# A change to a kernel

A Trainium2 kernel in raw Bass. Each change is traced through the code before it is run; then its result is given, and at the end why.

## The inputs

The reference program's inputs, by name, type and shape:

~~~text
x: float32 [32, 64, 512]
ctx_1024: float32 [32, 1601, 512]
L0_xattn_w_sim: float32 [1536]
L0_xattn_b_sim: float32 [1]
L0_xattn_W_qv: float32 [2048, 512]
L0_xattn_b_qv: float32 [512]
L0_attn_decay: float32 [512]
L0_attn_Wr: float32 [512, 512]
L0_attn_br: float32 [512]
L0_attn_Wg: float32 [512, 512]
L0_attn_bg: float32 [512]
L0_attn_Wo: float32 [512, 512]
L0_attn_bo: float32 [512]
L0_attn_ln_w: float32 [512]
L0_attn_ln_b: float32 [512]
L0_ffn_gate_w: float32 [8, 512]
L0_ffn_gate_up_proj: float32 [8, 512, 1024]
L0_ffn_down_proj: float32 [8, 512, 512]
~~~

## The kernel

This version passes the check below. Parts that the changes do not touch are left out, as marked.

~~~python
from contextlib import ExitStack
import concourse.bass as bass
from concourse import mybir
F32 = mybir.dt.float32
F32R = mybir.dt.float32r
BF16 = mybir.dt.bfloat16
I32 = mybir.dt.int32
U32 = mybir.dt.uint32
ALU = mybir.AluOpType
ACT = mybir.ActivationFunctionType
AX = mybir.AxisListType
P = 128
# ... lines 13 to 15 left out
        self.B, self.L, self.D = x.shape
# ... lines 17 to 19 left out
        self.C = self.D // P
# ... lines 21 to 25 left out
def bcast_row(vec):
    return vec.rearrange("(o d) -> o d", o=1).to_broadcast([P, vec.shape[0]])
TWO = 6
TAIL_POS = 12
AV_ORDER = [*range(TWO, 13), *range(TWO)]
# ... lines 31 to 35 left out
Q = 32
QUADS = P // Q
def turn_order(front, back):
    bank = ([], [])
# ... lines 40 to 42 left out
    for q in range(len(AT_TILES) if front else 0):
# ... lines 44 to 55 left out
def later(p, n):
    return not isinstance(p, int) or p >= n
def cross_attention(nc, sh, ident, x, ctx, w_sim, b_sim, W_qv, b_qv, x1, x2, ahead):
    D, C, JT, JMAIN, JTAIL, PAIRS = sh.D, sh.C, sh.JT, sh.JMAIN, sh.JTAIL, sh.PAIRS
    ONE = JT - TWO
    DB = D // Q
    sems = []
    with ExitStack() as stack:
        def sb(name, shape, dt=F32):
            return stack.enter_context(nc.sbuf_tensor(name, shape, dt))
        def sem(name):
            sems.append(nc.alloc_semaphore(name=name))
# ... lines 68 to 74 stand in the diff
        w12 = sb("w12", [P, 2 * C, D])
        x_sb = sb("x_sb", [P, D])
        xb = [sb(f"xb{s}", [P, D]) for s in range(2)]
        tok_rows = sb("tok_rows", [P, D])
        hcT = [sb(f"hcT{s}", [P, C, P]) for s in range(2)]
        probsT = sb("probsT", [P, JT, P])
        hqT = sb("hqT", [P, C, P])
        wb = sb("wb", [P, 2, 2, D])
# ... lines 83 to 91 stand in the diff
        ve = sb("ve", [P, 1])
        nmean = sb("nmean", [P, 1])
        rstd = sb("rstd", [P, 1])
        nr = sb("nr", [P, 1])
        mhalf = sb("mhalf", [P, 1])
        s1 = sb("s1", [P, 1])
        mx3 = sb("mx3", [P, 3])
# ... lines 99 to 107 left out
        rinv = sb("rinv", [1, 2])
        brow = sb("brow", [1, P])
        ones1 = sb("ones1", [1, P])
        hcb = sb("hcb", [P, C, 2])
        S = stack.enter_context(nc.psum_tensor("S", [P, 4, 512], F32))
        T = [stack.enter_context(nc.psum_tensor(f"T{s}", [P, 512], F32)) for s in range(2)]
        O = stack.enter_context(nc.psum_tensor("O", [P, 512], F32))
# ... lines 115 to 121 stand in the diff
        ctx_one_in = [sem(f"ctx_one_in{i}") for i in range(len(PARTS_ONE))]
        tail_zero = sem("tail_zero")
        turned = sem("turned")
        av_one = sem("av_one")
        x1_out = sem("x1_out")
        consts = sem("consts")
        stat_done = sem("stat_done")
        ln_ready = sem("ln_ready")
# ... lines 130 to 136 stand in the diff
        t_free = [sem(f"t_free{s}") for s in range(2)]
        qk_done = sem("qk_done")
        mx_done = sem("mx_done")
        nmx_ready = sem("nmx_ready")
        tcol_ready = sem("tcol_ready")
        exp_done = sem("exp_done")
        z_done = sem("z_done")
        rz_ready = sem("rz_ready")
        nrm_done = sem("nrm_done")
        erow_ready = sem("erow_ready")
        bsm_done = sem("bsm_done")
        brow_ready = sem("brow_ready")
        brow_full, hcb_step = sem("brow_full"), sem("hcb_step")
        hcb_done = sem("hcb_done")
        wb_step, wb_ready, wb_used = sem("wb_step"), sem("wb_ready"), sem("wb_used")
        av_done = sem("av_done")
# ... lines 153 to 158 stand in the diff
            return JTAIL if pos == TAIL_POS else P
        def context(s, b, pos):
            if pos < TWO:
                return ctx_two[s][b], pos
            return ctx_one[b], pos - TWO
        def part_dmas(i):
            return 2 * (2 if PARTS_ONE[i][2] else 1)
        def bodies(eng, body):
            body(-1, 0, "first", 1)
            body(0, 0, "full", 2)
            with eng.Fori(0, (PAIRS - 4) // 2) as i:
# ... lines 170 to 174 left out
        block = stack.enter_context(nc.Block())
        @block.sync
        def _(sp):
# ... lines 178 to 181 left out
            def load_two(s, pair):
                for b in range(2):
                    sp.dma_start(ctx_two[s][b][:, 0:TWO, :], rows_of(ctx[pair, b], 0, TWO)).then_inc(ctx_two_in[s], 16)
            def load_part(i, pair):
                t0, n, tail = PARTS_ONE[i]
                for b in range(2):
                    sp.dma_start(ctx_one[b][:, t0 - TWO:t0 - TWO + n, :], rows_of(ctx[pair, b], t0, n)).then_inc(ctx_one_in[i], 16)
                    if tail:
# ... lines 190 to 200 stand in the diff
            sp.wait_ge(tail_zero, 2)
            for i in range(len(PARTS_ONE)):
                load_part(i, 0)
            sp.wait_ge(hc_ready, 1)
            sp.wait_ge(xb_ready, 1)
            load_x(1)
            w_rows = W_qv.rearrange("(k p) e -> p k e", p=P)
            sp.dma_start(w12[:], w_rows[:, C:3 * C, :]).then_inc(w12_in, 16)
            sp.dma_start(w0[:], w_rows[:, 0:C, :]).then_inc(wqv_in, 16)
            sp.dma_start(w3[:], w_rows[:, 3 * C:4 * C, :]).then_inc(wqv_in, 16)
            load_two(1, 1)
            def step(p, s, load, store):
# ... lines 213 to 218 stand in the diff
                    sp.dma_start(x1[prev], xb[1 - s][:]).then_inc(x1_out, 16)
                for i in range(len(PARTS_ONE)):
                    sp.wait_ge(av_one, len(PARTS_ONE) * p + i + 1)
                    load_part(i, nxt)
                if load:
                    sp.wait_ge(av_done, p + 1)
                    load_two(s, after)
                    sp.wait_ge(hc_ready, p + 2)
# ... lines 227 to 242 left out
        @block.gpsimd
        def _(pool):
# ... lines 245 to 251 left out
            def power(f):
                pool.wait_ge(ln_ready, 2 * f + 2)
                if later(f, 1):
                    pool.wait_ge(hc_ready, f)
# ... lines 256 to 258 left out
            def own_weights(p, c):
# ... lines 260 to 262 left out
                for b in range(2):
                    pool.tensor_tensor(wb[:, slot, b], w3[:, c], hcb[:, c, b, None].to_broadcast([P, D]), ALU.mult).then_inc(wb_step, 1)
# ... lines 265 to 267 left out
            def body(p, s, step, loads):
# ... lines 269 to 276 left out
                    if later(f, 2):
                        pool.wait_ge(x1_out, 16 * (f - 1))
                    pool.wait_ge(x_in, 16 * (f + 1))
                    pool.tensor_tensor(xb[1 - s if step != "first" else 0][:], x_sb[:], bqv_b[:], ALU.add).then_inc(xb_ready, 1)
                if step == "full":
                    own_weights(p, 2)
# ... lines 283 to 289 stand in the diff
        def _(pe):
            def fill(bank, name, p, step):
                pe.wait_ge(t_free[bank], turn(bank, name, p, step))
            def turn_tile(bank, name, src, p, step):
                fill(bank, name, p, step)
                for c in range(C):
                    last = pe.transpose(T[bank][:, c * P:(c + 1) * P], src[:, c * P:(c + 1) * P], ident[:])
                last.then_inc(t_full[bank], 1)
            def turn_probs(q, p, step):
# ... lines 299 to 302 left out
                for i in range(n):
                    pos = AV_ORDER[n0 + i]
                    rows = tile_rows(pos)
                    last = pe.transpose(T[bank][0:rows, i * P:(i + 1) * P], probs[:, pos * P:pos * P + rows], ident[:])
                last.then_inc(t_full[bank], 1)
            def turn_tokens(f):
                pe.wait_ge(hc_ready, f + 1)
                pe.wait_ge(exp_done, EXPS * f)
# ... lines 311 to 328 stand in the diff
                for c in chunks:
                    last = pe.matmul(Y[:], lhsT[:, c, :], w12[:, w + c, :], start=False, stop=(w > 0 and c == C - 1))
                return last
            def own_product(p, s, chunks):
                for c in chunks:
                    pe.wait_ge(wb_ready, 2 * (C * p + c + 1))
                    for b in range(2):
                        last = pe.matmul(Y[64 * b:64 * b + 64, :], hcT[s][:, c, 64 * b:64 * b + 64], wb[:, c % 2, b, :],
                                         start=c == 0, stop=False)
# ... lines 338 to 349 stand in the diff
                        pe.transpose(T[1][0:1, 0:P], tcol[:], ident[:]).then_inc(t_full[1], 1)
                    for b in range(2):
                        rows = tile_rows(pos)
                        src, i = context(s, b, pos)
                        last = pe.matmul(O[64 * b:64 * b + 64, :], probsT[0:rows, n, 64 * b:64 * b + 64],
                                         src[0:rows, i, :], start=(n == 0), stop=(n == JT - 1))
# ... lines 356 to 362 left out
            def body(p, s, step, loads):
                front, back = step != "last", step != "first"
                f, fs = p + 1, (1 - s) if back else 0
                half = C // 2
                if back:
                    values(p, s, step)
                    pe.wait_ge(hcb_step, p + 1)
                    own_product(p, s, (0,))
                    pe.wait_ge(hqh_ready, p + 1)
                    turn_tile(0, "hqh", tok_rows, p, step)
                    own_product(p, s, (1,))
                    if first(p):
                        pe.wait_ge(w12_in, 16)
# ... lines 376 to 388 stand in the diff
                    own_product(p, s, range(half, C))
                if front:
                    turn_probs(0, p, step)
                    turn_probs(1, p, step)
                if back:
                    product(f3, C, range(half, C)).then_inc(y_done, 1)
                if front:
                    turn_probs(2, p, step)
                    turn_probs(3, p, step)
                if loads is not None:
                    turn_tokens(f + 1)
            bodies(pe, body)
        def drain_probs(eng, copy, q, p, step):
            bank = (q + 1) % 2
            n0, n = AT_TILES[q]
            eng.wait_ge(av_done, p + 1)
            eng.wait_ge(t_full[bank], turn(bank, f"probs{q}", p, step) + 1)
            full = n - 1 if AV_ORDER[n0 + n - 1] == TAIL_POS else n
            last = copy(probsT[:, n0:n0 + full, :], T[bank][:, 0:full * P].rearrange("p (t i) -> p t i", i=P))
            if full < n:
                last = copy(probsT[0:JTAIL, n0 + full, :], T[bank][0:JTAIL, full * P:n * P])
            last.then_inc(t_free[bank], 1)
        @block.scalar
        def _(act):
            copy = nc.scalar.copy
            def norm(f):
                act.wait_ge(nr_ready, f + 1)
                act.activation(tok_rows[:], x_sb[:], ACT.Identity, scale=rstd[:, 0:1], bias=nr[:, 0:1]).then_inc(hc_ready, 1)
            def tokens(f, fs):
                act.wait_ge(hcT_full, f + 1)
# ... lines 419 to 430 stand in the diff
                if back:
                    act.wait_ge(t_free[1], turn(1, "trow", p, step) + 1)
# ... lines 433 to 444 stand in the diff
                    if front:
                        act.wait_ge(s1_ready, f + 1)
                    act.activation(tok_rows[:], O[:], ACT.Copy, scale=rz[:, 0:1]).then_inc(hqh_ready, 1)
# ... lines 448 to 459 stand in the diff
                        act.wait_ge(rz_ready, f)
                    S4 = S[:, :, 0:JT * Q].rearrange("p a (t r) -> p a t r", r=Q)
                    probs4 = probs.rearrange("p (t a r) -> p a t r", a=QUADS, r=Q)
                    def exp(i, a0, a1, pos, n, w):
                        act.activation(probs4[:, a0:a1, pos:pos + n, 0:w], S4[:, a0:a1, pos:pos + n, 0:w], ACT.Exp, bias=nmx[:, 0:1],
                                       accum_out=z4[:, i:i + 1]).then_inc(exp_done, 1)
                    full = JTAIL // Q
                    exp(0, 0, QUADS, TWO, TAIL_POS - TWO, Q)
                    exp(1, 0, full, TAIL_POS, 1, Q)
                    exp(2, full, full + 1, TAIL_POS, 1, JTAIL % Q)
                    exp(3, 0, QUADS, 0, TWO, Q)
                    drain_probs(act, copy, 1, p, step)
                    drain_probs(act, copy, 2, p, step)
# ... lines 473 to 489 stand in the diff
                    dve.wait_ge(hc_ready, f)
                dve.bn_stats(stats[:], x_sb[:])
                dve.drain()
                dve.bn_aggr(mv[:], stats[:]).then_inc(stat_done, 1)
                dve.wait_ge(stat_done, f + 1)
                dve.tensor_scalar(ve[:], mv[:, 1:2], LN_EPS, None, ALU.add).then_inc(ln_ready, 1)
# ... lines 496 to 499 left out
            def turn_tiles(pos, n, src, i, b):
                return dve.transpose(ctxT[:, pos:pos + n, b], src[:, i:i + n, :].rearrange("p t (k r) -> p t k r", r=Q))
            def turn_ahead(f, fs, loads, turns):
                if loads is not None:
                    dve.wait_ge(ctx_two_in[fs], 32 * loads)
                    if later(f, 1):
                        dve.wait_ge(qk_done, f)
                for u in turns:
                    turn_tiles(u // 2 * 2, 2, ctx_two[fs][u % 2], u // 2 * 2, u % 2)
            def turn_part(f, i):
                pos, n, tail = PARTS_ONE[i]
                dve.wait_ge(ctx_one_in[i], 16 * part_dmas(i) * (f + 1))
                for b in range(2):
                    last = turn_tiles(pos, n, ctx_one[b], pos - TWO, b)
                for b in range(2 if tail else 0):
                    last = dve.transpose(ctxT[0:96, JT - 1, b], ctx_one[b][0:96, ONE - 1, :].rearrange("p (k r) -> p k r", r=Q))
                last.then_inc(turned, 1)
            def row_max(f):
                full, end = JTAIL // Q, (JT - 1) * Q
                dve.wait_ge(qk_done, f + 1)
                dve.tensor_reduce(mx3[:, 0:1], S[:, 0:full, 0:end + Q], axis=AX.XY, op=ALU.max).then_inc(mx_done, 1)
                dve.tensor_reduce(mx3[:, 1:2], S[:, full:QUADS, 0:end], axis=AX.XY, op=ALU.max).then_inc(mx_done, 1)
                dve.tensor_reduce(mx3[:, 2:3], S[:, full, end:end + JTAIL % Q], axis=AX.X, op=ALU.max).then_inc(mx_done, 1)
# ... lines 523 to 526 left out
            def body(p, s, step, loads):
                front, back = step != "last", step != "first"
                f, fs = p + 1, (1 - s) if back else 0
                if front:
                    dve.wait_ge(hc_ready, f + 1)
                    dve.wait_ge(tcol_ready, f)
                    dve.tensor_tensor_reduce(out=f3[:].rearrange("p c i -> p (c i)"), in0=tok_rows[:], in1=w1_b[:], scale=1.0, scalar=0.0,
                                             op0=ALU.mult, op1=ALU.add, accum_out=s1[:]).then_inc(s1_ready, 1)
                if back:
# ... lines 536 to 540 left out
                    dve.tensor_tensor(erow[:].rearrange("o (b i) -> o b i", b=2), row,
                                      nrm[:, :, None].to_broadcast([1, 2, 64]), ALU.add).then_inc(t_free[1], 1)
                if back and front:
                    turn_ahead(f, fs, None, (3,))
                if back:
# ... lines 546 to 552 left out
                    dve.tensor_tensor(brow[:].rearrange("o (b i) -> o b i", b=2), e3,
                                      rinv[:, :, None].to_broadcast([1, 2, 64]), ALU.mult).then_inc(brow_ready, 1)
                if front and back:
                    turn_ahead(f, fs, None, (4,))
                if back:
                    dve.wait_ge(brow_full, p + 1)
                    if front:
                        dve.wait_ge(s1_ready, f + 1)
                    dve.tensor_tensor(f3[:], hcT[s][:], Y[:, None, 0:P].to_broadcast([P, C, P]),
# ... lines 562 to 566 left out
                if front and back:
                    turn_ahead(f, fs, None, (5,))
# ... lines 569 to 577 left out
                if front:
                    for i in range(len(PARTS_ONE)):
                        turn_part(f, i)
                if back and front:
                    second_factor(p, s, step)
                if loads is not None:
                    norm_stats(f + 1)
                if front:
# ... lines 586 to 588 left out
                    if loads is not None:
                        turn_ahead(f + 1, s if back else 1, loads, (0,))
                    drain_probs(dve, copy, 0, p, step)
# ... lines 592 to 596 left out
                    if loads is not None:
# ... lines 598 to 600 left out
            def second_factor(p, s, step):
                dve.wait_ge(hqT_ready, p + 1)
                dve.wait_ge(hcb_done, p + 1)
                dve.tensor_tensor(f3[:], hcT[s][:], T[0][:].rearrange("p (c i) -> p c i", c=C),
                                  ALU.mult).then_inc(t_free[0], 1)
            norm_stats(0)
            turn_ahead(0, 0, 1, range(TWO))
# ... lines 608 to 610 left out
def make_identity(nc, ident):
    with nc.semaphore("ident_zero") as ident_zero, nc.Block() as block:
        @block.gpsimd
        def _(pool):
            pool.memset(ident[:], 0.0).then_inc(ident_zero, 1)
            pool.wait_ge(ident_zero, 1)
            pool.affine_select(out=ident[:], in_=ident[:], compare_op=ALU.not_equal, fill=1.0, base=0,
                               pattern=[[-1, P]], channel_multiplier=1).then_inc(ident_zero, 1)
class RecurrenceWeights:
    def __init__(self, nc, sh, Wr, Wo, decay, ln_w, ln_b, bo, gate_w, stack):
        def sb(name, shape):
            return stack.enter_context(nc.sbuf_tensor(name, shape, F32))
# ... lines 623 to 626 left out
        self.transfers = [(rows[:], src.rearrange("(k p) d -> p k d", p=P)) for rows, src in ((self.Wr, Wr), (self.Wo, Wo))]
        self.transfers += [(rows[:], bcast_row(src)) for rows, src in ((self.ln_w, ln_w), (self.ln_b, ln_b), (self.bo, bo))]
        self.transfers += [(self.gate_w[:], gate_w)]
        self.transfers += [(self.decay[c * sh.B:(c + 1) * sh.B, :],
                            decay[c * P:(c + 1) * P].rearrange("(o d) -> o d", o=1).to_broadcast([sh.B, P])) for c in range(sh.C)]
# ... lines 632 to 641 left out
    def load(self, eng):
        for dst, src in self.transfers:
            eng.dma_start(dst, src).then_inc(self.loaded, 16)
class GatesAhead:
    def __init__(self, nc, sh, x1, Wg, x2, stack):
        self.tiles = 8
        self.wg_rows = x2[:, self.tiles:self.tiles + sh.C, :]
        self.x_in, self.w_in = (stack.enter_context(nc.semaphore(n)) for n in ("gates_x_in", "gates_w_in"))
        self.transfers = [(self.wg_rows, Wg.rearrange("(k p) d -> p k d", p=P), self.w_in),
                          (x2[:, 0:self.tiles, :], x1[0:self.tiles].rearrange("k p d -> p k d"), self.x_in)]
    def load(self, eng):
        for dst, src, done in self.transfers:
            eng.dma_start(dst, src).then_inc(done, 16)
def recurrence_gates(nc, sh, ident, x1, bg, br, decay, u_d, c_d, rw, rt, ahead):
    D, C, N = sh.D, sh.C, sh.N
    TILES = N // P
    with ExitStack() as stack:
        def sb(name, shape, dt=F32):
            return stack.enter_context(nc.sbuf_tensor(name, shape, dt))
        def sem(name):
            return stack.enter_context(nc.semaphore(name))
# ... lines 663 to 668 left out
        xt = rt.x2
# ... lines 670 to 685 left out
        MID, END = ahead.tiles, ahead.tiles + C
# ... lines 687 to 704 left out
        block = stack.enter_context(nc.Block())
        u_rows = u_d.rearrange("(c b) l e -> (b l) c e", c=C)
        c_rows = c_d.rearrange("(c b) l e -> (b l) c e", c=C)
        @block.sync
# ... lines 709 to 725 left out
        @block.gpsimd
# ... lines 727 to 768 left out
        @block.tensor
        def _(pe):
            pe.wait_ge(ahead.w_in, 16)
            for k in range(C):
                for c in range(C):
                    last = pe.transpose(WT[k][:, c * P:(c + 1) * P], wg_rows[:, k, c * P:(c + 1) * P], ident[:])
                last.then_inc(wT_full, 1)
            pe.wait_ge(wL_ready, C)
            def turn(k, s):
# ... lines 778 to 780 left out
                for c in range(C):
                    last = pe.transpose(T[s][:, c * P:(c + 1) * P], xn[s][:, c * P:(c + 1) * P], ident[:])
# ... lines 783 to 802 left out
            for n in range(C):
# ... lines 804 to 806 left out
                for c in range(C):
                    last = pe.transpose(T[n % 2][:, c * P:(c + 1) * P], rw.w_perm[n % 2][:, c, :], ident[:])
                last.then_inc(wr_full, 1)
        @block.scalar
        def _(act):
            for k in range(C):
                act.wait_ge(wT_full, k + 1)
                act.copy(wgH[:, :, k * P:(k + 1) * P], WT[k][:].rearrange("p (c e) -> p c e", c=C)).then_inc(wH_ready, 1)
            def norm(k, s):
# ... lines 816 to 821 left out
                act.activation(xn[s][:], tile, ACT.Identity, scale=rstd[s][:, 0:1], bias=nr[s][:, 0:1]).then_inc(xn_ready, 1)
            def drain(k, s):
# ... lines 824 to 826 left out
                act.copy(xnH[s][:], T[s][:].rearrange("p (c i) -> p c i", c=C)).then_inc(xnH_ready, 1)
# ... lines 828 to 852 left out
            for n in range(C):
                act.wait_ge(wr_full, n + 1)
                act.copy(rw.WrT[:, :, n * P:(n + 1) * P], T[n % 2][:].rearrange("p (c e) -> p c e", c=C)).then_inc(wr_ready, 1)
        @block.vector
        def _(dve):
# ... lines 858 to 877 left out
            def low_w(k):
                dve.wait_ge(wH_ready, k + 1)
                part = slice(k * P, (k + 1) * P)
# ... lines 881 to 899 left out
            def permute_wr(n):
# ... lines 901 to 903 left out
                dst, rows = rw.permuted(n, rw.Wr[:, n])
                dve.tensor_copy(dst, rows).then_inc(wr_permuted, 1)
# ... lines 906 to 933 left out
class Routing:
    def __init__(self, nc, sh, x2, stack):
        self.region = P + sh.N
        self.tiles = (2 * sh.N + sh.E * (P - 1)) // P
        self.spare = self.tiles - 2 * sh.N // P
        self.rows = sh.E * self.region + self.spare * P
        tiles, E = sh.N // P, sh.E
        def sb(name, shape, dt=F32):
            return stack.enter_context(nc.sbuf_tensor(name, shape, dt))
        self.x2 = x2
        self.ew = sb("ew", [P, tiles, E])
        self.rank = sb("rank", [P, tiles, E])
        self.places = sb("places", [P, tiles, 2])
# ... lines 947 to 949 left out
        self.row_i, self.slot_i, self.part_i = (sb(n, [P, self.tiles], I32) for n in ("row_i", "slot_i", "part_i"))
        self.te_i = sb("te_i", [P, E], I32)
        self.x_rows = nc.dram_tensor("routed_x", (self.rows, sh.D), F32, kind="Internal").ap()
        self.y_rows = nc.dram_tensor("routed_y", (self.tiles * P, sh.D), F32, kind="Internal").ap()
def recurrence(nc, sh, ident, x1, u_d, c_d, rw, rt, ex):
    D, C, E, B = sh.D, sh.C, sh.E, sh.B
# ... lines 956 to 959 left out
    with ExitStack() as stack:
        def sb(name, shape, dt=F32):
            return stack.enter_context(nc.sbuf_tensor(name, shape, dt))
        def sem(name):
            return stack.enter_context(nc.semaphore(name))
        def psum(name):
            return stack.enter_context(nc.psum_tensor(name, [P, 512], F32))
# ... lines 967 to 996 left out
        earlier = sb("earlier", [P, E, E])
# ... lines 998 to 1003 left out
        tile_no = sb("tile_no", [P, rt.tiles])
        tile_no_i = sb("tile_no_i", [P, rt.tiles], I32)
# ... lines 1006 to 1015 left out
        past = sb("past", [P, rt.tiles, E])
        hop = sb("hop", [P, rt.tiles, E])
        rowf = sb("rowf", [P, rt.tiles])
        ef = sb("ef", [P, rt.tiles])
        s3, s6 = sb("s3", [P, rt.tiles]), sb("s6", [P, rt.tiles])
        slotf = sb("slotf", [P, rt.tiles])
# ... lines 1022 to 1040 left out
        block = stack.enter_context(nc.Block())
# ... lines 1042 to 1048 left out
        def walk(eng, body):
# ... lines 1050 to 1053 left out
        def scattered(k, loads):
            return 32 * ((k - 4) // 2 if isinstance(k, int) else loads - 3)
        def idx(eng, k):
            return k if isinstance(k, int) else eng.snap(k)
        @block.sync
        def _(sp):
# ... lines 1060 to 1072 left out
            unwritten = [range(first_unwritten + i, rt.tiles, AHEAD) for i in range(AHEAD)]
# ... lines 1074 to 1098 left out
        @block.gpsimd
        def _(pool):
# ... lines 1101 to 1115 left out
            pool.iota(tile_no_i[:], pattern=[[1, rt.tiles]], base=0, channel_multiplier=0).then_inc(iotas, 1)
# ... lines 1117 to 1139 left out
            def add_bo(j, s, half, loads):
                cols = slice(half * D // 2, (half + 1) * D // 2)
                if half == 0:
                    pool.wait_ge(x_in[s], 16 * loads)
# ... lines 1144 to 1146 left out
            def body(k, n, scan, loads):
                s = n % 2
                bo_loads = (k + 1) // 2 if isinstance(k, int) else loads - 1 + s
# ... lines 1150 to 1160 left out
                for st in range(ST):
                    if not (st == 0 and first(k)):
                        t = ST * k + st
                        pool.wait_ge(h_ready, t)
                        if st == 0:
                            pool.wait_ge(uc_in[s], 32 * loads)
# ... lines 1167 to 1184 left out
        @block.tensor
        def _(pe):
            def turn_weight(n):
# ... lines 1188 to 1190 left out
                for c in range(C):
                    last = pe.transpose((Yb, XT)[n % 2][:, c * P:(c + 1) * P], w_perm[n % 2][:, c, :], ident[:])
                last.then_inc(wo_full, 1)
            def bo_product(c):
                pe.wait_ge(bo_step, c + 1)
                pe.matmul(Bo[:, c * P:(c + 1) * P], bo_col[:, c:c + 1].to_broadcast([P, P]), ident[:],
                          start=True, stop=True).then_inc(bo_full, 1)
            def turn_router():
                pe.wait_ge(rw.loaded, rw.all_loaded)
                for c in range(C):
                    last = pe.transpose(Lg[:, c * E:(c + 1) * E], gw[:, c * P:(c + 1) * P], ident[0:E, 0:E])
# ... lines 1202 to 1210 left out
            def logits(j, chunks):
# ... lines 1212 to 1217 left out
                for c in chunks:
                    last = pe.matmul(Lg[:, 0:B], xn3T[:, c, :], gwT[:, c, None, :].to_broadcast([P, B // E, E]),
# ... lines 1220 to 1231 left out
            def turn_y(j, s):
# ... lines 1233 to 1236 left out
                for c in range(C):
                    last = pe.transpose(Yb[:, c * P:(c + 1) * P], yT[s][:, c].rearrange("p t b -> p (t b)"), ident[:])
                last.then_inc(y_full, 1)
            def turn_xn3(j, n):
# ... lines 1241 to 1243 left out
                for c in range(C):
                    last = pe.transpose(XT[:, c * P:(c + 1) * P], xn3[n][:, c * P:(c + 1) * P], ident[:])
                last.then_inc(xn3_full, 1)
            def prefix(j):
# ... lines 1248 to 1250 left out
                pe.matmul(Rk[:, 0:P], tri[:], oh[:, None, :].to_broadcast([P, P // E, E]), start=True, stop=False)
                pe.matmul(Rk[:, 0:P], ones[:], rt.acc[:, None, :].to_broadcast([P, P // E, E]),
                          start=False, stop=True).then_inc(pfx_done, 1)
            def body(k, n, scan, loads):
# ... lines 1255 to 1283 left out
            pe.matmul(Rk[:, 0:P], ones[:], rt.acc[:, None, :].to_broadcast([P, P // E, E]), start=True, stop=True).then_inc(cnt_full, 1)
        @block.scalar
        def _(act):
            act.wait_ge(rw.loaded, rw.all_loaded)
            act.activation(df_h[:], dec_h[:], ACT.Sigmoid).then_inc(df_ready, 1)
            def take_wo(k):
                act.wait_ge(wo_full, k + 1)
                act.copy(WoT[:, :, k * P:(k + 1) * P],
                         (Yb, XT)[k % 2][:].rearrange("p (c e) -> p c e", c=C)).then_inc(wo_ready, 1)
            def take_router():
                act.wait_ge(router_full, 1)
                act.copy(gwT[:], Lg[:, 0:C * E].rearrange("p (c e) -> p c e", c=C)).then_inc(gwT_ready, 1)
            def take_xn3(j):
# ... lines 1297 to 1299 left out
                act.copy(xn3T[:], XT[:].rearrange("p (c i) -> p c i", c=C)).then_inc(xn3T_ready, 1)
            def exp(j):
                tile = rt.ew[:, idx(act, j), :]
                act.wait_ge(nmx_ready, j + 1)
                act.activation(tile, Lg[:, 0:E], ACT.Exp, bias=nmx[:, 0:1]).then_inc(ex_ready, 1)
            def norm3(k, n, loads):
                tile = rt.x2[:, idx(act, k - 2), :]
                act.wait_ge(rs3_ready, 2 * (k - 1))
                if has(k - 6):
                    act.wait_ge(x_scattered[n % 2], scattered(k, loads))
                act.activation(xn3[(n - 2) % RING][:], tile, ACT.Identity, scale=rs3[:, 0:1], bias=nr3[:, 0:1]).then_inc(xn3_ready, 1)
            def body(k, n, scan, loads):
# ... lines 1312 to 1320 left out
                if has(k - 2):
                    norm3(k, n, loads)
# ... lines 1323 to 1329 left out
        @block.vector
        def _(dve):
            def scale_bo(k):
                dve.tensor_tensor_reduce(out=w_scaled[:], in0=rw.Wo[:, k], in1=lnb_b[:], scale=1.0, scalar=0.0,
                                         op0=ALU.mult, op1=ALU.add, accum_out=bo_col[:, k:k + 1]).then_inc(bo_step, 1)
            def scale_wo(k):
                dve.wait_ge(bo_step, k + 1)
                dve.tensor_tensor_reduce(out=w_scaled[:], in0=rw.Wo[:, k], in1=lnw_b[:], scale=1.0, scalar=0.0,
# ... lines 1338 to 1354 left out
            def norm_stats(src, st, mv, ve, nm, done, ready, j):
# ... lines 1356 to 1360 left out
                if nm is not None:
# ... lines 1362 to 1367 left out
            def residual(j, s):
                tile = rt.x2[:, idx(dve, j), :]
# ... lines 1370 to 1373 left out
            def stats3(j):
                tile = rt.x2[:, idx(dve, j), :]
# ... lines 1376 to 1385 left out
            def compare_experts(j):
                n = TOP_OPS * j
                ew = rt.ew[:, idx(dve, j), :]
                other, this = ew[:, None, :].to_broadcast([P, E, E]), ew[:, :, None].to_broadcast([P, E, E])
# ... lines 1390 to 1398 left out
            def rank_experts(j):
# ... lines 1400 to 1404 left out
                dve.tensor_tensor(oh2[:], rank[:, None, :].to_broadcast([P, 2, E]),
                                  rt.second[:, :, None].to_broadcast([P, 2, E]), ALU.is_equal).then_inc(top_step, 1)
                dve.tensor_scalar(oh[:], rank, 2.0, None, ALU.is_lt).then_inc(top_step, 1)
            def row_places(k, n, loads):
# ... lines 1409 to 1415 left out
                dve.tensor_tensor(row2[:], oh2[:], row[:, None, :].to_broadcast([P, 2, E]), ALU.mult).then_inc(place_step, 1)
# ... lines 1417 to 1420 left out
                if has(k - 6):
                    dve.wait_ge(x_scattered[n % 2], scattered(k, loads))
                dve.tensor_copy(pl_i[n % 2][:], plf[:]).then_inc(places_ready, 1)
            def scan_step(k, s, st, loads):
                t = ST * k + st
                if st == 0:
                    dve.wait_ge(uc_in[s], 32 * loads)
# ... lines 1428 to 1437 left out
            def body(k, n, scan, loads):
                s = n % 2
                if scan:
                    scan_step(k, s, 0, loads)
# ... lines 1442 to 1448 left out
                if scan:
                    scan_step(k, s, 1, loads)
# ... lines 1451 to 1458 left out
                if scan:
                    scan_step(k, s, 2, loads)
# ... lines 1461 to 1468 left out
                if scan:
                    scan_step(k, s, 3, loads)
# ... lines 1471 to 1474 left out
                if has(k - 4):
                    row_places(k, n, loads)
# ... lines 1477 to 1490 left out
            then(dve.tensor_tensor(more[:], cnt[:, :, None].to_broadcast([P, E, TILES]),
                                   step_no[:, None, :].to_broadcast([P, E, TILES]), ALU.is_gt))
            then(dve.tensor_reduce(nt[:], more[:], axis=AX.X, op=ALU.add))
            then(dve.tensor_tensor(upto[:], low[:], nt[:, None, :].to_broadcast([P, E, E]), ALU.mult))
            then(dve.tensor_reduce(te[:], upto[:], axis=AX.X, op=ALU.add))
            then(dve.tensor_tensor(base[:], base[:], cnt[:], ALU.add),
                 dve.tensor_scalar(rt.te_i[:], te[:], 1.0, None, ALU.add),
                 dve.memset(rt.first_row[:, E:E + 1], float(E * rt.region - P * (rt.tiles - rt.spare))))
            then(dve.scalar_tensor_tensor(rt.first_row[:, 0:E], te[:], -float(P), base[:], ALU.mult, ALU.add))
            then(dve.tensor_tensor(jump[:], rt.first_row[:, 1:E + 1], rt.first_row[:, 0:E], ALU.subtract))
            then(dve.tensor_tensor(past[:], tile_no[:, :, None].to_broadcast([P, rt.tiles, E]),
                                   te[:, None, :].to_broadcast([P, rt.tiles, E]), ALU.is_ge))
            then(dve.tensor_tensor(hop[:], past[:], jump[:, None, :].to_broadcast([P, rt.tiles, E]), ALU.mult),
# ... lines 1504 to 1514 left out
class Experts:
# ... lines 1516 to 1524 left out
    def load(self, eng, e, part):
        s = e % self.SLOTS
        eng.dma_start(self.low[:, s, part].bitcast(F32), self.sources[part][e].rearrange("(c p) f -> p c f", p=P)
                      ).then_inc(self.w_in[s] if e < self.SLOTS else self.w_next[part], 16)
def experts(nc, sh, ident, ex, rt, out):
    D, C, E, F, SLOTS, PARTS = sh.D, sh.C, sh.E, ex.F, ex.SLOTS, ex.PARTS
    TOKEN_TILES, ST = sh.N // P, P // sh.B
# ... lines 1532 to 1534 left out
    TILES = rt.tiles
    assert TILES % 2 == 1
    with ExitStack() as stack:
        def sb(name, shape, dt=F32):
            return stack.enter_context(nc.sbuf_tensor(name, shape, dt))
        def sem(name):
            return stack.enter_context(nc.semaphore(name))
        def psum(name):
            return stack.enter_context(nc.psum_tensor(name, [P, 512], F32))
# ... lines 1544 to 1557 left out
        weight = [sb(f"c_weight{i}", [P, TOKEN_TILES]) for i in range(2)]
# ... lines 1559 to 1573 left out
        block = stack.enter_context(nc.Block())
        out_tiles = out.rearrange("b (k t) d -> k t b d", t=ST)
        def store_rows(eng, half):
            mine = range(POOLS + half, TOKEN_TILES, 2)
            for k in mine:
                eng.wait_ge(dve_added, k - POOLS + 1)
                for t in range(ST):
                    eng.dma_start(out[:, k * ST + t, :], rt.x2[t * sh.B:(t + 1) * sh.B, k, :]).then_inc(dve_out[half], 16)
            eng.wait_ge(dve_out[half], 16 * ST * len(mine))
        def entry(eng, tab, t, lo, hi):
            return eng.value_load(tab[0:1, bass.ds(t if isinstance(t, int) else eng.snap(t), 1)], min_val=lo, max_val=hi)
        @block.sync
        def _(sp):
            last_row = rt.rows - P
# ... lines 1588 to 1590 left out
            def store(t, s):
                rows = bass.ds(t * P if isinstance(t, int) else sp.snap(t * P), P)
                sp.wait_ge(y_ready, t + 1)
                sp.dma_start(rt.y_rows[rows, :], yt[s][:]).then_inc(y_out[s], 16)
# ... lines 1595 to 1612 left out
        @block.gpsimd
        def _(pool):
# ... lines 1615 to 1636 left out
            for i in range(2):
# ... lines 1638 to 1646 left out
                def add(k):
                    n = i * FIRSTS + k
                    yk, x2 = y[i * TOKEN_TILES + k], rt.x2[:, k, :]
                    pool.wait_ge(own_in[i][k % LEAD], 16 * (k // LEAD + 1))
                    pool.tensor_tensor(yk, yk, weight[i][:, k:k + 1].to_broadcast([P, D]), ALU.mult).then_inc(weighted, 1)
# ... lines 1652 to 1654 left out
                    pool.tensor_tensor(x2, x2, yk, ALU.add).then_inc(pool_added, 1)
# ... lines 1656 to 1658 left out
                for k in range(own):
# ... lines 1660 to 1662 left out
                    if i:
                        pool.wait_ge(pool_added, FIRSTS + k + 1)
                        pool.dma_start(out_tiles[k], rt.x2[:, k, :]).then_inc(pool_out, 16)
# ... lines 1666 to 1669 left out
        @block.tensor
        def _(pe):
            def turn_x(t, s, n):
# ... lines 1673 to 1675 left out
                for c in range(C):
                    last = pe.transpose(TX[:, c * P:(c + 1) * P], xt[s][:, c * P:(c + 1) * P], ident[:])
                last.then_inc(x_full, 1)
            def turn_h(t):
# ... lines 1680 to 1682 left out
                for c in range(C):
                    last = pe.transpose(TH[:, c * P:(c + 1) * P], h[:, c * P:(c + 1) * P], ident[:])
# ... lines 1685 to 1699 left out
            def body(t, s, n):
# ... lines 1701 to 1713 left out
                if later(t, 1) and n is not None:
# ... lines 1715 to 1727 left out
        @block.scalar
        def _(act):
            def take_x(t, s):
# ... lines 1731 to 1733 left out
                act.copy(xH[s][:], TX[:].rearrange("p (c i) -> p c i", c=C)).then_inc(xH_ready, 1)
            def take_h(t):
                act.wait_ge(h_full, t + 1)
                act.wait_ge(tile_done, t + 1)
                act.copy(hH[:], TH[:].rearrange("p (c i) -> p c i", c=C)).then_inc(hH_ready, 1)
# ... lines 1739 to 1746 left out
            def high_first(e, part):
                act.copy(high[:, e, part], ex.low[:, e, part].bitcast(F32)).then_inc(w_high, 1)
# ... lines 1749 to 1761 left out
        @block.vector
        def _(dve):
# ... lines 1764 to 1799 left out
            def token_places():
                dve.wait_ge(w_step, 1)
                dve.tensor_tensor(prod[:], hot[:], rt.first_row[:, None, 0:E].to_broadcast([P, 2 * TOKEN_TILES, E]),
# ... lines 1803 to 1813 left out
                dve.tensor_tensor(kept[:], place_r[:], order[:, :, None].to_broadcast([P, TOKEN_TILES, 2]),
                                  ALU.is_equal).then_inc(place_step, 1)
                dve.tensor_tensor(swapped[:], place_r[:], below[:, :, None].to_broadcast([P, TOKEN_TILES, 2]),
# ... lines 1817 to 1823 left out
            def rank_weights():
                dve.tensor_tensor(hot[:].rearrange("p (k w) e -> p k w e", w=2),
                                  rt.rank[:, :, None, :].to_broadcast([P, TOKEN_TILES, 2, E]),
                                  rt.second[:, None, :, None].to_broadcast([P, TOKEN_TILES, 2, E]), ALU.is_equal).then_inc(w_step, 1)
                dve.tensor_reduce(total[:], rt.ew[:], axis=AX.X, op=ALU.add).then_inc(w_step, 1)
                dve.wait_ge(w_step, 1)
                dve.tensor_tensor(prod[:].rearrange("p (k w) e -> p k w e", w=2), hot[:].rearrange("p (k w) e -> p k w e", w=2),
                                  rt.ew[:, :, None, :].to_broadcast([P, TOKEN_TILES, 2, E]), ALU.mult).then_inc(w_step, 1)
# ... lines 1832 to 1835 left out
                dve.tensor_tensor(part_w[:], part_w[:], rs[:, :, None].to_broadcast([P, TOKEN_TILES, 2]), ALU.mult).then_inc(w_step, 1)
            def token_weights():
# ... lines 1838 to 1840 left out
                for _ in range(2):
# ... lines 1842 to 1847 left out
                    dve.tensor_tensor(part_w[:], part_w[:], rs[:, :, None].to_broadcast([P, TOKEN_TILES, 2]), ALU.mult).then_inc(w_step, 1)
# ... lines 1849 to 1853 left out
                dve.tensor_reduce(weight[0][:], kept[:], axis=AX.X, op=ALU.add).then_inc(weights_made, 1)
                dve.tensor_reduce(weight[1][:], swapped[:], axis=AX.X, op=ALU.add).then_inc(weights_made, 1)
# ... lines 1856 to 1877 left out
            def first(k):
                x2 = rt.x2[:, k, :]
                dve.scalar_tensor_tensor(x2, y[k], weight[0][:, k:k + 1], x2, ALU.mult, ALU.add).then_inc(first_added, 1)
            def second(k):
                x2 = rt.x2[:, k, :]
# ... lines 1883 to 1886 left out
                dve.scalar_tensor_tensor(x2, y[TOKEN_TILES + k], weight[1][:, k:k + 1], x2, ALU.mult, ALU.add).then_inc(dve_added, 1)
# ... lines 1888 to 1891 left out
def program(nc, x, ctx, w_sim, b_sim, W_qv, b_qv, decay, Wr, br, Wg, bg, Wo, bo, ln_w, ln_b, gate_w, gate_up, down, out):
    sh = Shapes(x, ctx, gate_w)
    C = sh.C
# ... lines 1895 to 1897 left out
    with ExitStack() as stack:
        ident = stack.enter_context(nc.sbuf_tensor("ident", [P, P], F32))
        make_identity(nc, ident)
        x2 = stack.enter_context(nc.sbuf_tensor("x2", [P, sh.N // P, sh.D], F32))
        ahead = GatesAhead(nc, sh, x1, Wg, x2, stack)
        cross_attention(nc, sh, ident, x.rearrange("(p b) l d -> p (b l) d", b=2), ctx.rearrange("(p b) j d -> p b j d", b=2),
                        w_sim, b_sim, W_qv, b_qv, x1, x2, ahead)
        rt = Routing(nc, sh, x2, stack)
        ex = Experts(nc, sh, gate_up, down, stack)
        with ExitStack() as inner:
            rw = RecurrenceWeights(nc, sh, Wr, Wo, decay, ln_w, ln_b, bo, gate_w, inner)
            recurrence_gates(nc, sh, ident, x1, bg, br, decay, u_d, c_d, rw, rt, ahead)
            recurrence(nc, sh, ident, x1, u_d, c_d, rw, rt, ex)
        experts(nc, sh, ident, ex, rt, out)
# ... lines 1912 to 1928 left out
~~~

## The check

Each version is built for the chip and then run in the instruction-level simulator with its race detector on. The run must end, and the outputs must be finite and agree with the reference within bounds. A version can fail by a data race, a semaphore race, a deadlock, NaN or inf, wrong values, a read of memory that it has not written, or a refusal by the build. The simulator fills memory that was never written with NaN and refuses most reads of bytes that still belong to an earlier tile. The race detector takes semaphore waits and drains, with what follows from them, as order. Queue order serves between TensorE's matmuls and transposes, except in the row-tile case below; on another engine it does not order a compute instruction's write after an earlier compute instruction's read, whatever the distance. It also counts as data races, when nothing orders them, two engines on one PSUM bank and 32-partition quadrant, reads included; two matmuls from different row tiles of one tiling mode into one bank and quadrant; and two Pool instructions in which different Q7 cores both read or both write the same 16 partitions, the cores being counted from each operand's start partition. A wait on an engine's compute instruction covers its earlier compute instructions. Most reads of SBUF or PSUM bytes last written under another tensor's name are refused, padding included.

## Change 1, to the kernel above

~~~diff
--- before.py
+++ after.py
@@ -68,7 +68,8 @@
             return sems[-1]
         ctx_two = [[x2[:, b * TWO:(b + 1) * TWO, :] for b in range(2)], [sb(f"ctx_two{b}", [P, TWO, D]) for b in range(2)]]
         ctx_one = [sb(f"ctx_one{b}", [P, ONE, D]) for b in range(2)]
-        qr = x2[:, 2 * TWO:2 * TWO + C, :].rearrange("p c (e i) -> p (c e) i", e=QUADS)
+        qr = x2[:, 2 * TWO:2 * TWO + C, :].rearrange("p e (c i) -> p e c i", c=C)
+        q3 = sb("q3", [P, C, P])
         w0, w3 = sb("w0", [P, C, D]), sb("w3", [P, C, D])
         ctxT = sb("ctxT", [P, JT, 2, DB, Q])
         probs = ctxT[:, JT - 2:JT].rearrange("p t b k j -> p (t b k j)")[:, 0:JT * P]
@@ -83,9 +84,7 @@
         f3 = sb("f3", [P, C, P])
         w1_b = sb("w1_b", [P, D])
         bqv_b = sb("bqv_b", [P, D])
-        spread = sb("spread", [P, P])
-        w2R = sb("w2R", [P, DB])
-        w3R = sb("w3R", [P, DB])
+        w2c, w3c = sb("w2c", [P, C]), sb("w3c", [P, C])
         bsim_b = sb("bsim_b", [P, 1])
         stats = sb("stats", [P, 6])
         mv = sb("mv", [P, 2])
@@ -115,7 +114,6 @@
         Y = stack.enter_context(nc.psum_tensor("Y", [P, 512], F32))
         const_in = sem("const_in")
         wqv_in, w12_in = sem("wqv_in"), sem("w12_in")
-        spread_ready = sem("spread_ready")
         hqT_ready = sem("hqT_ready")
         x_in = sem("x_in")
         ctx_two_in = [sem(f"ctx_two_in{s}") for s in range(2)]
@@ -130,7 +128,7 @@
         rstd_ready, nr_ready = sem("rstd_ready"), sem("nr_ready")
         hc_ready = sem("hc_ready")
         xb_ready = sem("xb_ready")
-        q_full, q_ready = sem("q_full"), sem("q_ready")
+        q_full, q_ready, q_in = sem("q_full"), sem("q_ready"), sem("q_in")
         hcT_full, hcT_ready = sem("hcT_full"), sem("hcT_ready")
         s1_ready = sem("s1_ready")
         t_full = [sem(f"t_full{s}") for s in range(2)]
@@ -153,6 +151,10 @@
         hqh_ready = sem("hqh_ready")
         y_done = sem("y_done")
         x1_ready = sem("x1_ready")
+        def replicate(eng):
+            for e in range(QUADS):
+                for a in range(QUADS):
+                    eng.dma_start(qr[a * Q:(a + 1) * Q, e], q3[e * Q:(e + 1) * Q]).then_inc(q_in, 16)
         def first(p):
             return isinstance(p, int) and p == 0
         def tile_rows(pos):
@@ -190,11 +192,9 @@
                         sp.dma_start(ctx_one[b][0:JTAIL, ONE - 1, :], ctx[pair, b][JMAIN:sh.J, :]).then_inc(ctx_one_in[i], 16)
             load_x(0)
             sp.dma_start(w1_b[:], bcast_row(w_sim[0:D])).then_inc(const_in, 16)
-            with nc.allow_non_contiguous_dma(reason="two small weight vectors, a column for each block of 32"):
-                for a in range(QUADS):
-                    rows = slice(a * Q, (a + 1) * Q)
-                    sp.dma_start(w2R[rows, :], w_sim[D:2 * D].rearrange("(k s) -> s k", s=Q)).then_inc(const_in, 16)
-                    sp.dma_start(w3R[rows, :], w_sim[2 * D:3 * D].rearrange("(k s) -> s k", s=Q)).then_inc(const_in, 16)
+            with nc.allow_non_contiguous_dma(reason="two small weight vectors, a column for each chunk"):
+                sp.dma_start(w2c[:], w_sim[D:2 * D].rearrange("(c p) -> p c", p=P)).then_inc(const_in, 16)
+                sp.dma_start(w3c[:], w_sim[2 * D:3 * D].rearrange("(c p) -> p c", p=P)).then_inc(const_in, 16)
             sp.dma_start(bsim_b[:], bcast_row(b_sim)).then_inc(const_in, 16)
             sp.dma_start(bqv_b[:], bcast_row(b_qv)).then_inc(const_in, 16)
             load_two(0, 0)
@@ -213,6 +213,8 @@
                 nxt = p + 1 if isinstance(p, int) else sp.snap(p + 1)
                 if load:
                     after = p + 2 if isinstance(p, int) else sp.snap(p + 2)
+                sp.wait_ge(q_ready, C * (p + 2))
+                replicate(sp)
                 if store:
                     prev = p - 1 if isinstance(p, int) else sp.snap(p - 1)
                     sp.wait_ge(x1_ready, p)
@@ -283,7 +285,7 @@
                     own_weights(p, 3)
                 if loads is not None:
                     power(f + 1)
-            pool.wait_ge(const_in, 176)
+            pool.wait_ge(const_in, 80)
             power(0)
             bodies(pool, body)
         @block.tensor
@@ -311,18 +313,17 @@
                 for c in range(C):
                     last = pe.transpose(S[:, QUADS - 1, c * P:(c + 1) * P], tok_rows[:, c * P:(c + 1) * P], ident[:])
                 last.then_inc(hcT_full, 1)
-            def spread_queries(f, fs):
-                pe.wait_ge(hcT_ready, f + 1)
-                for e in range(QUADS):
-                    rows = slice(e * Q, (e + 1) * Q)
-                    pe.matmul(S[:, e, :], spread[rows, :], hcT[fs][rows].rearrange("p c i -> p (c i)"),
-                              start=True, stop=True).then_inc(q_full, 1)
+            def turn_early(f):
+                pe.wait_ge(hc_ready, f + 1)
+                for c in range(C):
+                    last = pe.transpose(O[:, c * P:(c + 1) * P], tok_rows[:, c * P:(c + 1) * P], ident[:])
+                last.then_inc(q_full, 1)
             def scores():
                 for k in range(DB):
                     for a in range(QUADS):
                         tiles = JT if a * Q < JTAIL else JT - 1
                         for b in range(2):
-                            last = pe.matmul(S[64 * b:64 * b + 64, a, 0:tiles * Q], qr[a * Q:(a + 1) * Q, k, 64 * b:64 * b + 64],
+                            last = pe.matmul(S[64 * b:64 * b + 64, a, 0:tiles * Q], qr[a * Q:(a + 1) * Q, k % QUADS, k // QUADS, 64 * b:64 * b + 64],
                                              ctxT[a * Q:(a + 1) * Q, 0:tiles, b, k, :], start=(k == 0), stop=(k == DB - 1))
                 return last
             def product(lhsT, w, chunks):
@@ -338,12 +339,11 @@
                     last.then_inc(wb_used, 1)
             def values(p, s, step):
                 pe.wait_ge(hqh_ready, p)
+                pe.wait_ge(q_ready, C * (p + 1 if step == "last" else p + 2))
                 for n, pos in enumerate(AV_ORDER):
                     for q in range(len(AT_TILES)):
                         if AT_TILES[q][0] == n:
                             pe.wait_ge(t_free[(q + 1) % 2], turn((q + 1) % 2, f"probs{q}", *before(p)) + 1)
-                    if n == 2 and step != "last":
-                        spread_queries(p + 1, 1 - s)
                     if n == 1:
                         pe.wait_ge(tcol_ready, p + 1)
                         fill(1, "trow", p, step)
@@ -376,13 +376,15 @@
                     pe.wait_ge(hqT_ready, p + 1)
                     product(hqT, 0, range(C))
                 else:
-                    pe.wait_ge(spread_ready, QUADS)
+                    turn_early(f)
                     turn_tokens(f)
-                    spread_queries(f, fs)
                 if front:
                     pe.wait_ge(turned, len(PARTS_ONE) * (f + 1))
-                    pe.wait_ge(q_ready, DB * (f + 1))
+                    pe.wait_ge(q_in, 16 * QUADS * QUADS * (f + 1))
+                    pe.wait_ge(hcT_ready, f + 1)
                     scores().then_inc(qk_done, 1)
+                    if loads is not None:
+                        turn_early(f + 1)
                 if back:
                     pe.wait_ge(t_free[0], turn(0, "hqh", p, step) + 1)
                     product(f3, C, range(half))
@@ -419,12 +421,13 @@
                 if later(f, 2):
                     act.wait_ge(y_done, f - 1)
                 act.copy(hcT[fs][:], S[:, QUADS - 1, :].rearrange("p (c i) -> p c i", c=C)).then_inc(hcT_ready, 1)
-            def queries(f, e):
-                act.wait_ge(q_full, QUADS * f + e + 1)
+            def queries(f):
+                act.wait_ge(q_full, f + 1)
+                if later(f, 1):
+                    act.wait_ge(q_in, 16 * QUADS * QUADS * f)
                 for c in range(C):
-                    k = c * QUADS + e
-                    act.activation(qr[:, k, :], S[:, e, c * P:(c + 1) * P], ACT.Identity,
-                                   scale=w3R[:, k:k + 1], bias=w2R[:, k:k + 1]).then_inc(q_ready, 1)
+                    act.activation(q3[:, c, :], O[:, c * P:(c + 1) * P], ACT.Identity,
+                                   scale=w3c[:, c:c + 1], bias=w2c[:, c:c + 1]).then_inc(q_ready, 1)
             def body(p, s, step, loads):
                 front, back = step != "last", step != "first"
                 f, fs = p + 1, (1 - s) if back else 0
@@ -433,12 +436,10 @@
                     act.wait_ge(brow_ready, p)
                     act.activation(erow[:], erow[:], ACT.Exp).then_inc(erow_ready, 1)
                 else:
+                    queries(f)
+                    act.wait_ge(q_ready, C)
+                    replicate(act)
                     tokens(f, 0)
-                if front:
-                    if later(f, 1):
-                        act.wait_ge(qk_done, f)
-                    queries(f, 0)
-                    queries(f, 1)
                 if back:
                     act.wait_ge(av_done, p + 1)
                     act.wait_ge(rz_ready, p + 1)
@@ -448,12 +449,10 @@
                     act.wait_ge(t_full[0], turn(0, "hqh", p, step) + 1)
                     act.wait_ge(y_done, p)
                     act.copy(hqT[:], T[0][:].rearrange("p (c i) -> p c i", c=C)).then_inc(hqT_ready, 1)
-                if front:
-                    queries(f, 2)
-                    queries(f, 3)
                 if loads is not None:
                     act.wait_ge(s1_ready, f + 1)
                     norm(f + 1)
+                    queries(f + 1)
                 if front:
                     act.wait_ge(nmx_ready, f + 1)
                     if later(f, 1):
@@ -473,17 +472,13 @@
                     drain_probs(act, copy, 3, p, step)
                 if loads is not None:
                     tokens(f + 1, s if back else 1)
-            for e in range(QUADS):
-                rows = slice(e * Q, (e + 1) * Q)
-                act.copy(spread[rows, :].rearrange("p (a s) -> p a s", a=QUADS),
-                         ident[rows, None, rows].to_broadcast([Q, QUADS, Q])).then_inc(spread_ready, 1)
-            act.wait_ge(const_in, 176)
+            act.wait_ge(const_in, 80)
             norm(0)
             bodies(act, body)
         @block.vector
         def _(dve):
             copy = nc.vector.tensor_copy
-            dve.wait_ge(const_in, 176)
+            dve.wait_ge(const_in, 80)
             def norm_stats(f):
                 dve.wait_ge(x_in, 16 * f + 16)
                 if later(f, 1):
~~~

### Trace

1. The hunks in order:
 - `qr` keeps the storage `x2[:, 12:16, :]`, now viewed as [P, e, c, i]. `q3` [P, C, P] is new in SBUF.
 - `spread`, `w2R`, `w3R` go; `w2c`, `w3c` [P, C] come.
 - `spread_ready` goes; `q_in` comes.
 - `replicate(eng)`: 16 SBUF-to-SBUF DMAs, q3 to qr, on `q_in`.
 - Constant loads: eight small DMAs become two.
 - SP `step`: waits on `q_ready`, then replicates.
 - Pool, ACT and DVE: `const_in` 176 becomes 80.
 - PE: `spread_queries` (bank S) becomes `turn_early` (bank O); `scores` indexing changes.
 - PE `values`: new `q_ready` wait, no spreading inside. PE `body`: new waits before `scores`, and `turn_early(f + 1)` after it.
 - ACT: `queries` reads O and writes q3, is called at new places, and its `qk_done` wait goes. The spread copies go.

2. Constants. Old transfers: w1_b 1, w2R/w3R 8, bsim 1, bqv 1 = 11, times 16 = 176. New: 1 + 2 + 1 + 1 = 5, times 16 = 80. All three waits say 80. `w2c[p, c]` = w_sim[D + 128c + p]. ACT waits for 80 before `norm(0)`, so the first `queries(0)` has them.

3. Index meaning. D is 512 from the [P, 512] banks, so C = 4 and DB = 16. The old block was `k = c * QUADS + e`, holding rows e*32..e*32+31 of chunk c. The new read is `qr[a*Q.., k % QUADS, k // QUADS, ...]`, so k = 7 gives e = 3, c = 1, matching. `replicate` copies `q3[96:128]`, shape [32, 4, 128], to `qr[a*Q:(a+1)*Q, 3]`, the same shape. Partitions come from dim 0 only on both sides. The value is O chunk c (transposed tokens) times `w3c[:, c]` plus `w2c[:, c]`, which is the old query. The moving operand `ctxT[.., b, k, :]` is unchanged. Values agree.

4. Body -1. PE: `turn_early(0)` waits `hc_ready` 1 and raises `q_full` to 1. ACT: `queries(0)` waits `q_full` 1, makes `q_ready` 4, waits 4, and issues 16 DMAs (256 on `q_in`). PE `turn_tokens(0)` feeds `tokens(0)`. `scores` waits `q_in` 256 and `hcT_ready` 1. The Trainium skill's DMA page says data has landed only at the full increment; 256 is the sum of all issued, so no partial count passes. Then `turn_early(1)` waits `hc_ready` 2, which `norm(1)` gives; x(1) was loaded before SP's steps. ACT `queries(1)` waits `q_full` 2 and `q_in` 256, giving `q_ready` 8.

5. Can SP's replicate overwrite qr while `scores` still reads it? Step p = 0 waits `q_ready` 8. That follows `queries(1)`, which follows `q_full` 2, raised by PE after the `scores` of f = 0. A wait on a PE instruction covers its earlier ones, so those reads have ended. For middle p, `q_ready` C*(p+2) follows `q_full` p+2, which follows the `scores` of f = p. Closed by `turn_early(f + 1)` standing after `scores()`.

6. Can q3 be overwritten while DMAs read it? `queries(f)` waits `q_in` 256*f when f >= 1. In body 0, `queries(2)` waits 512: ACT's 256 plus SP step 0's 256. SP needs only `q_ready` 8, already reached, so this neither races nor blocks.

7. Can `q_in` be met by different increments? Set f+1 is issued only after `queries(f+1)` has passed `q_in` 256(f+1), and after PE passed the same value before `scores(f)`. Each threshold equals everything issued. The sets from the ACT and SP queues are thereby separated too. The last set, f = PAIRS-1, is waited on by PE in body PAIRS-2.

8. Bank O. Writers are `values` and `turn_early`; the printed readers are the `hqh` activation and `queries`.
 - `values(p)` after `queries(p+1)`: `pe.wait_ge(q_ready, C * (p + 2))`; for p = 0 that is 8. In the last body it is C*(p+1) = C*PAIRS, the total.
 - `turn_early(p+2)` after the `hqh` read in body p: it waits `hc_ready` p+3, raised by `norm(p+2)`, which ACT issues after the `hqh` activation. The wait covers that read.
 - `turn_early(1)` after the O reads of `queries(0)`: `norm(1)` is later on ACT, covered likewise.
 While `queries` reads O, PE goes on to Y, or for `queries(0)` to S and for `queries(1)` to `turn_probs`, which writes T. No shared bank.

9. `tok_rows`. `norm(1)` overwrites it after `tokens(0)` waited `hcT_full` 1, later on PE than `turn_early(0)`, and after `s1_ready` 1. In body p+1, the `hqh` write waits `av_done`, later on PE than `turn_early(p+2)` and `turn_tokens(p+2)`. Closed.

10. Does PE now stall on `turn_early(p+2)` in a cycle? It needs `norm(p+2)`, so `nr_ready`, so Pool's `power(f + 1)` behind `own_weights(p, 3)`. That slot (3 % 2 = 1) was last used by `own_product(p, s, (1,))`, issued before `scores`. The later `own_product(p, s, range(half, C))` is not needed. Slot 0, for chunk 2, was released by chunk 0 likewise. The exact `wb_used` wait is left out, but two slots need no more than this.
 DVE reaches `norm_stats(f + 1)` after `turn_part` and `second_factor`; the latter needs `hqT_ready` and `hcb_done`, not the f3 product behind the stall. x(p+2) comes from SP step p, after `av_done` p+1, raised earlier on PE. Pool's xb add waits `x1_out` 16*p, stores made through step p after `x1_ready` p. No cycle.

11. SP's new wait at the head of step p needs body p-1, and from SP only earlier steps: among others, contexts from steps p-1 and p-2, x(p+1) from step p-1. For p = 0 all are preloaded. Step p stops at PAIRS-2, since it loads pair p+1, so `C*(p+2)` reaches at most C*PAIRS, the exact total of queries.

12. Removed waits. Does anything lose order without ACT's `qk_done` f or the `hcT_ready` wait in `spread_queries`? `scores` writes S bank 3 after `pe.wait_ge(hcT_ready, f + 1)`, so the hcT copy is done. S banks 0 to 2 are covered by `exp_done` EXPS*f in `turn_tokens(f)`. `own_product(p)` reads hcT[s] after `hcT_ready` p+1 was passed in body p-1. ACT's writes of probs into ctxT follow `nmx_ready`, itself behind `qk_done`. The hcT rewrite still waits `y_done`.

13. Legality and storage. ACT reads PSUM with fp32 and per-partition scale and bias, and writes SBUF. The `replicate` DMAs from SP and ACT are same-dtype copies, each run 2 KiB. `qr` holds x2 rows 12 to 15; `ctx_two[0]` holds 0 to 11 and the gates' early loads hold 0 to 11. Every qr byte is written by four e and four a before `scores`, under the name x2. The tensors' own sizes grow by 2048 + 32 − 512 − 128 = 1440 bytes a partition; the total cannot be formed. The semaphore count is unchanged.

14. Weighing. No fault was found. The riskiest new access is SP's replicate into `qr` against the previous `scores`; it is closed by `sp.wait_ge(q_ready, C * (p + 2))` through `act.wait_ge(q_full, f + 1)` and `turn_early` behind `scores`. What remains is the unseen SBUF total and unprinted uses of O. The forecast is that it passes.

Verdict before the run: it passes the check (chance of passing: 85 in 100).

### Result

The version passed the check.

## Why change 1 passed

A near version failed with a data race:

~~~text
PsumBankConflict: PSUM bank conflict (core 0): PE WRITE(S) and the earlier Activation READ(S) both use PSUM bank 3, partitions 0-31, and nothing orders them: the earlier instruction is Activation instruction #22 and engine PE is only synchronized with Activation instructions through #5.
Prior Instruction I-2256 : ACT TensorCopy wait:S[hcT_full]>=1 out=[dt.float32@hcT0_set:[[512, 128], [1, 512]]] in=[dt.float32@S_set+1536:[[2048, 128], [1, 512]]]  update:S[hcT_ready]++1
[cut]
~~~

From that version to this one:

~~~diff
--- before.py
+++ after.py
@@ -215,5 +215,4 @@
                     after = p + 2 if isinstance(p, int) else sp.snap(p + 2)
                 sp.wait_ge(q_ready, C * (p + 2))
-                sp.wait_ge(qk_done, p + 1)
                 replicate(sp)
                 if store:
@@ -383,4 +382,5 @@
                     pe.wait_ge(turned, len(PARTS_ONE) * (f + 1))
                     pe.wait_ge(q_in, 16 * QUADS * QUADS * (f + 1))
+                    pe.wait_ge(hcT_ready, f + 1)
                     scores().then_inc(qk_done, 1)
                     if loads is not None:
~~~

The easiest place to break is bank 3 of `S`. `turn_tokens` puts the transposed tokens in `S[:, QUADS - 1, ...]`, ACT copies them into `hcT`, and `scores` then writes all four banks of `S`. Change 1 deletes `spread_queries`, which held PE's `pe.wait_ge(hcT_ready, f + 1)`. The change puts the same wait before `scores()`.

The near version lacked it. For f = 0 its other waits there do not cover the copy: `turned` comes from DVE, which by then has waited on ACT only through `hc_ready`, and `q_in` counts ACT's own transfers, which depend only on `queries`, which ACT runs before `tokens`. The message shows this. The ACT copy from `S_set+1536` into `hcT0_set` updates `hcT_ready`, and PE is synchronized with ACT only through #5, while the copy is #22. The PE write is likely the first `scores` matmul into bank 3. The rule, two engines on one bank and quadrant with nothing ordering them, comes from the message and the check; the PSUM page of the Trainium skill also calls it a hardware error.

The dropped `sp.wait_ge(qk_done, p + 1)` was redundant. `sp.wait_ge(q_ready, C * (p + 2))` needs `queries(p + 1)`, hence `q_full` p + 2, raised by `turn_early(p + 1)` after the `scores` of f = p on PE.

The trace in hindsight. The forecast was right. Step 12 decided it: it asked what the deleted waits had ordered and closed bank 3 with `pe.wait_ge(hcT_ready, f + 1)`, the line the near version lacked. Step 5 rightly rested the `qr` overwrite on `q_full`, so the removed `qk_done` wait was not needed. Step 10 rested on the left-out `wb_used` wait, and its claim about where x(p+2) is loaded rests on left-out SP lines; step 13 could not form the SBUF total. The pass settles that the space fits and, in the simulator, that there is no deadlock and that unprinted uses of `O` do not conflict.

To carry over. When a change deletes a helper that held a semaphore wait, list what that wait ordered for later instructions on the same engine, and check that another wait, already there or new, or an explicit drain covers each one; here, PE's rewrite of a PSUM bank after ACT's copy out of it.
